# DLRM tower: two extra one-hot-looked-up tables in the second half, a trimmed interaction matmul, and a split of the transpose evacuation between ScalarE and VectorE

A Trainium2 kernel in raw Bass, reviewed for correctness before it was run.

## The reference

~~~python
import numpy as np
import jax
import jax.numpy as jnp
def _softmax(x, axis=-1):
    return jax.nn.softmax(x, axis=axis)
def _gelu(x):
    return jax.nn.gelu(x, approximate=True)
def _silu(x):
    return jax.nn.silu(x)
def _sigmoid(x):
    return jax.nn.sigmoid(x)
def _layernorm(x, axis=-1, eps=1e-05):
    m = jnp.mean(x, axis=axis, keepdims=True)
    v = jnp.var(x, axis=axis, keepdims=True)
    return (x - m) / jnp.sqrt(v + eps)
def _scatter_add(tgt, idx, src, axis=0):
    return tgt.at[idx].add(src)
def _segment_sum(src, seg, n):
    return jax.ops.segment_sum(src, seg, n)
kernel_name = 'mk_dlrm_tower_d1_rec_r8_fac55b'
def setup_inputs(seed: int=0):
    np.random.seed(seed)
    _w = jnp.asarray
    def _rec_inputs():
        import jax
        import jax.numpy as jnp
        _tk = jax.random.key(seed)
        ids = jnp.stack([jax.random.randint(jax.random.fold_in(_tk, 200 + f), (512,), 0, v, jnp.int32) for f, v in enumerate([12500, 1250, 125000, 1250, 12500, 12500, 1000, 1250, 1250, 1250, 12500, 1250, 1000, 1000, 1250, 12500, 1250, 1000, 12500, 1250, 1000, 1250, 1000, 1250, 1000, 12500])], axis=1)
        tbl_0 = 0.05 * jax.random.normal(jax.random.fold_in(_tk, 500 + 0), (12500, 128), jnp.float32)
        tbl_1 = 0.05 * jax.random.normal(jax.random.fold_in(_tk, 500 + 1), (1250, 128), jnp.float32)
        tbl_2 = 0.05 * jax.random.normal(jax.random.fold_in(_tk, 500 + 2), (125000, 128), jnp.float32)
        tbl_3 = 0.05 * jax.random.normal(jax.random.fold_in(_tk, 500 + 3), (1250, 128), jnp.float32)
        tbl_4 = 0.05 * jax.random.normal(jax.random.fold_in(_tk, 500 + 4), (12500, 128), jnp.float32)
        tbl_5 = 0.05 * jax.random.normal(jax.random.fold_in(_tk, 500 + 5), (12500, 128), jnp.float32)
        tbl_6 = 0.05 * jax.random.normal(jax.random.fold_in(_tk, 500 + 6), (1000, 128), jnp.float32)
        tbl_7 = 0.05 * jax.random.normal(jax.random.fold_in(_tk, 500 + 7), (1250, 128), jnp.float32)
        tbl_8 = 0.05 * jax.random.normal(jax.random.fold_in(_tk, 500 + 8), (1250, 128), jnp.float32)
        tbl_9 = 0.05 * jax.random.normal(jax.random.fold_in(_tk, 500 + 9), (1250, 128), jnp.float32)
        tbl_10 = 0.05 * jax.random.normal(jax.random.fold_in(_tk, 500 + 10), (12500, 128), jnp.float32)
        tbl_11 = 0.05 * jax.random.normal(jax.random.fold_in(_tk, 500 + 11), (1250, 128), jnp.float32)
        tbl_12 = 0.05 * jax.random.normal(jax.random.fold_in(_tk, 500 + 12), (1000, 128), jnp.float32)
        tbl_13 = 0.05 * jax.random.normal(jax.random.fold_in(_tk, 500 + 13), (1000, 128), jnp.float32)
        tbl_14 = 0.05 * jax.random.normal(jax.random.fold_in(_tk, 500 + 14), (1250, 128), jnp.float32)
        tbl_15 = 0.05 * jax.random.normal(jax.random.fold_in(_tk, 500 + 15), (12500, 128), jnp.float32)
        tbl_16 = 0.05 * jax.random.normal(jax.random.fold_in(_tk, 500 + 16), (1250, 128), jnp.float32)
        tbl_17 = 0.05 * jax.random.normal(jax.random.fold_in(_tk, 500 + 17), (1000, 128), jnp.float32)
        tbl_18 = 0.05 * jax.random.normal(jax.random.fold_in(_tk, 500 + 18), (12500, 128), jnp.float32)
        tbl_19 = 0.05 * jax.random.normal(jax.random.fold_in(_tk, 500 + 19), (1250, 128), jnp.float32)
        tbl_20 = 0.05 * jax.random.normal(jax.random.fold_in(_tk, 500 + 20), (1000, 128), jnp.float32)
        tbl_21 = 0.05 * jax.random.normal(jax.random.fold_in(_tk, 500 + 21), (1250, 128), jnp.float32)
        tbl_22 = 0.05 * jax.random.normal(jax.random.fold_in(_tk, 500 + 22), (1000, 128), jnp.float32)
        tbl_23 = 0.05 * jax.random.normal(jax.random.fold_in(_tk, 500 + 23), (1250, 128), jnp.float32)
        tbl_24 = 0.05 * jax.random.normal(jax.random.fold_in(_tk, 500 + 24), (1000, 128), jnp.float32)
        tbl_25 = 0.05 * jax.random.normal(jax.random.fold_in(_tk, 500 + 25), (12500, 128), jnp.float32)
        _rk = jax.random.fold_in(_tk, 7)
        r_dense_features = -0.000520686 + 1.00062 * jax.random.normal(jax.random.fold_in(_rk, 101), (512, 128), jnp.float32)
        W_top1 = 0.0405887 * jax.random.normal(jax.random.fold_in(_tk, 801), (607, 512), jnp.float32)
        W_top2 = 0.0441942 * jax.random.normal(jax.random.fold_in(_tk, 802), (512, 256), jnp.float32)
        W_top3 = 0.0625 * jax.random.normal(jax.random.fold_in(_tk, 803), (256, 1), jnp.float32)
        b_top1 = jnp.zeros((512,), jnp.float32)
        b_top2 = jnp.zeros((256,), jnp.float32)
        return (r_dense_features, ids, tbl_0, tbl_1, tbl_2, tbl_3, tbl_4, tbl_5, tbl_6, tbl_7, tbl_8, tbl_9, tbl_10, tbl_11, tbl_12, tbl_13, tbl_14, tbl_15, tbl_16, tbl_17, tbl_18, tbl_19, tbl_20, tbl_21, tbl_22, tbl_23, tbl_24, tbl_25, W_top1, b_top1, W_top2, b_top2, W_top3)
    r_dense_features, ids, tbl_0, tbl_1, tbl_2, tbl_3, tbl_4, tbl_5, tbl_6, tbl_7, tbl_8, tbl_9, tbl_10, tbl_11, tbl_12, tbl_13, tbl_14, tbl_15, tbl_16, tbl_17, tbl_18, tbl_19, tbl_20, tbl_21, tbl_22, tbl_23, tbl_24, tbl_25, W_top1, b_top1, W_top2, b_top2, W_top3 = _rec_inputs()
    def _L0_rec_setup():
        import jax, jax.numpy as jnp
        import numpy as np
        F = 26
        N = F + 1
        _TRIU_I, _TRIU_J = np.triu_indices(N, k=1)
        key = jax.random.key(seed)
        k1, k2 = jax.random.split(key)
        B, D = (2048, 128)
        dense_features = jax.random.normal(k1, (B, D), dtype=jnp.float32)
        sparse_features = jax.random.normal(k2, (B, F, D), dtype=jnp.float32)
        return {'dense_features': dense_features, 'sparse_features': sparse_features}
    _L0_rec_all = _L0_rec_setup()
    _L0_rec_in = {k: v for k, v in _L0_rec_all.items() if k in ()}
    del _L0_rec_all
    return {'r_dense_features': r_dense_features, 'ids': ids, 'tbl_0': tbl_0, 'tbl_1': tbl_1, 'tbl_2': tbl_2, 'tbl_3': tbl_3, 'tbl_4': tbl_4, 'tbl_5': tbl_5, 'tbl_6': tbl_6, 'tbl_7': tbl_7, 'tbl_8': tbl_8, 'tbl_9': tbl_9, 'tbl_10': tbl_10, 'tbl_11': tbl_11, 'tbl_12': tbl_12, 'tbl_13': tbl_13, 'tbl_14': tbl_14, 'tbl_15': tbl_15, 'tbl_16': tbl_16, 'tbl_17': tbl_17, 'tbl_18': tbl_18, 'tbl_19': tbl_19, 'tbl_20': tbl_20, 'tbl_21': tbl_21, 'tbl_22': tbl_22, 'tbl_23': tbl_23, 'tbl_24': tbl_24, 'tbl_25': tbl_25, 'W_top1': W_top1, 'b_top1': b_top1, 'W_top2': W_top2, 'b_top2': b_top2, 'W_top3': W_top3}
def reference(r_dense_features, ids, tbl_0, tbl_1, tbl_2, tbl_3, tbl_4, tbl_5, tbl_6, tbl_7, tbl_8, tbl_9, tbl_10, tbl_11, tbl_12, tbl_13, tbl_14, tbl_15, tbl_16, tbl_17, tbl_18, tbl_19, tbl_20, tbl_21, tbl_22, tbl_23, tbl_24, tbl_25, W_top1, b_top1, W_top2, b_top2, W_top3):
    import jax
    import jax.numpy as jnp
    def _L0_rec_ref(dense_features, sparse_features):
        import jax, jax.numpy as jnp
        import numpy as np
        F = 26
        N = F + 1
        _TRIU_I, _TRIU_J = np.triu_indices(N, k=1)
        combined = jnp.concatenate([dense_features[:, None, :], sparse_features], axis=1)
        interactions = jnp.einsum('bnd,bmd->bnm', combined, combined)
        interactions_flat = interactions[:, _TRIU_I, _TRIU_J]
        return jnp.concatenate([dense_features, interactions_flat], axis=1)
    e = jnp.stack([tbl_0[ids[:, 0]], tbl_1[ids[:, 1]], tbl_2[ids[:, 2]], tbl_3[ids[:, 3]], tbl_4[ids[:, 4]], tbl_5[ids[:, 5]], tbl_6[ids[:, 6]], tbl_7[ids[:, 7]], tbl_8[ids[:, 8]], tbl_9[ids[:, 9]], tbl_10[ids[:, 10]], tbl_11[ids[:, 11]], tbl_12[ids[:, 12]], tbl_13[ids[:, 13]], tbl_14[ids[:, 14]], tbl_15[ids[:, 15]], tbl_16[ids[:, 16]], tbl_17[ids[:, 17]], tbl_18[ids[:, 18]], tbl_19[ids[:, 19]], tbl_20[ids[:, 20]], tbl_21[ids[:, 21]], tbl_22[ids[:, 22]], tbl_23[ids[:, 23]], tbl_24[ids[:, 24]], tbl_25[ids[:, 25]]], axis=1)
    z = _L0_rec_ref(r_dense_features, e)
    z = z.reshape(z.shape[0], -1)
    h = jnp.concatenate([z, r_dense_features], axis=1)
    h = jnp.maximum(h @ W_top1 + b_top1, 0.0)
    h = jnp.maximum(h @ W_top2 + b_top2, 0.0)
    y = h @ W_top3
    return y
_drawn_inputs = setup_inputs
def setup_inputs(seed=0):
    import zlib
    import numpy as np
    out = dict(_drawn_inputs(seed))
    spreads = {'b_top1': (0.0, 0.1), 'b_top2': (0.0, 0.1)}
    factors = {}
    for name, (base, spread) in spreads.items():
        noise = np.random.default_rng([zlib.crc32(name.encode()), seed]).standard_normal(out[name].shape)
        drawn = base * np.exp(spread * noise) if base else spread * noise
        out[name] = jnp.asarray(drawn.astype(out[name].dtype))
    for name, factor in factors.items():
        out[name] = (out[name] * factor).astype(out[name].dtype)
    return out
~~~

## The kernel before

This version passed the check below.

~~~python
from contextlib import ExitStack
import concourse.bass as bass
from concourse import mybir
P = 128
ALU = mybir.AluOpType
ACT = mybir.ActivationFunctionType
F32 = mybir.dt.float32
F32R = mybir.dt.float32r
I32 = mybir.dt.int32
Q = 4
QP = P // Q
LINE = 4
SAMPLES = 4
SLOT = P
PARTS = 4
CHUNKS = 8
DVE_CHUNKS = (3, 6)
PICKED = (5, 6)
SPREAD = 4
RAW = 2
def dlrm_tower(nc, dense, ids, ids_by_table, tables, W1, b1, W2, b2, W3, out):
    B, D = dense.shape
    F = len(tables)
    N = F + 1
    H1 = W1.shape[1]
    H2 = W2.shape[1]
    TILES = B // P
    M1, M2 = H1 // P, H2 // P
    GROUPS = P // SAMPLES // PARTS
    HB = P // PARTS
    fit = [f for f in range(F) if tables[f].shape[0] <= CHUNKS * P and tables[f].shape[0] % CHUNKS == 0]
    A0, A = PICKED
    picked = fit[-A0:] + fit[-A:-A0]
    K = tables[picked[0]].shape[0] // CHUNKS
    assert all(tables[f].shape[0] == K * CHUNKS for f in picked)
    gathered_tables = [[f for f in range(F) if f not in picked[:n]] for n in PICKED]
    lines = []
    for t in range(TILES):
        features = [1 + f for f in gathered_tables[t * 2 // TILES]]
        first = LINE - 1 if t == 0 else LINE
        lines += [(t, features[:first])]
        lines += [(t, features[i:i + LINE]) for i in range(first, len(features), LINE)]
    assert TILES == LINE
    def line_of(t, i):
        return next(k for k in range(len(lines)) if lines[k][0] == t and 1 + gathered_tables[t * 2 // TILES][i] in lines[k][1])
    def lines_of(tiles):
        return sum(t < tiles for t, _ in lines)
    COPIES = 2
    AT = COPIES
    COLS = N - 1
    T4 = (COLS - COPIES) // Q
    assert D == P and N + COPIES <= QP and T4 * Q == COLS - COPIES
    assert W1.shape[0] == 2 * D + N * (N - 1) // 2
    def first_pair_row(j):
        return D + j * N - j * (j + 1) // 2
    def runs(features):
        found, i = [], 0
        while i < len(features):
            step = features[i + 1] - features[i] if i + 1 < len(features) else 1
            n = 1
            while i + n < len(features) and features[i + n] == features[i] + n * step:
                n += 1
            if n == 2 and step > 1 and i + 2 < len(features):
                n, step = 1, 1
            found.append((i, features[i], step, n))
            i += n
        return found
    HALF = B // 2
    picks = [(0, a) for a in range(A0)] + [(1, a) for a in range(A)]
    splits = {i: a for i, (h, a) in enumerate(picks) if h == 0 or a >= A0}
    TURN_AT = (0, 1, 3, 4)
    EARLY = 7
    def first_phase():
        line = 0
        for i in range(EARLY):
            yield "pick", i
            if i == 0:
                yield "turn_dense", 0
            if i in TURN_AT:
                yield "turn", line
                line += 1
        while line < lines_of(1):
            yield "turn", line
            line += 1
    def later_phases():
        line, pick = lines_of(1), EARLY
        for t in range(TILES):
            parts = [("interact", PARTS * t + i) for i in range(PARTS)]
            before = [("layer3", t - 1)] if t else []
            after = [("layer3", t)] if t == TILES - 1 else []
            first = ["pick"] if t == 0 else []
            work = [parts[0], *before, *first, parts[1], "pick", "turn", parts[2], "pick", "turn", parts[3],
                    "turn", ("layer1_low", t), "turn", ("layer1_high", t), "turn", "turn", ("layer2", t), *after]
            for w in work:
                if w == "pick":
                    if pick < len(picks) and (t > 0 or pick not in splits):
                        yield "pick", pick
                        pick += 1
                elif w == "turn":
                    if line < min(lines_of(t + 2), len(lines)):
                        yield "turn", line
                        line += 1
                else:
                    yield w
            assert line == min(lines_of(t + 2), len(lines))
    order = [*first_phase(), *later_phases()]
    def before(what, work):
        return sum(w == what for w, _ in order[:order.index(work)])
    pick_copied_by = ["act" if i % 2 else "dve" for i in range(len(picks))]
    with ExitStack() as ctx:
        def sb(name, shape, dt=F32):
            return ctx.enter_context(nc.sbuf_tensor(name, shape, dt))
        def psum(name, shape):
            return ctx.enter_context(nc.psum_tensor(name, shape, F32))
        def sem(name):
            return ctx.enter_context(nc.semaphore(name))
        ids_sb = sb("ids_sb", [P, TILES, F], I32)
        ids_spread = sb("ids_spread", [P, SPREAD, HALF], I32)
        dense_sb = sb("dense_sb", [P, TILES, D])
        rows = sb("rows", [P, 2, F - A0, D])
        raw = sb("raw", [K, RAW, CHUNKS, D])
        high = sb("high", [K, A, CHUNKS, D], F32R)
        low = sb("low", [K, A, CHUNKS, D], F32R)
        onehot = sb("onehot", [K, 2, CHUNKS, HALF], F32R)
        row_of = sb("row_of", [K, CHUNKS])
        minus_row_of = sb("minus_row_of", [K, CHUNKS])
        turned = sb("turned", [P, TILES, P, QP])
        pairs = sb("pairs", [P, T4, P])
        ident = sb("ident", [P, P])
        zero = sb("zero", [P, 1])
        w_pairs = sb("w_pairs", [P, T4, H1])
        w_dense = sb("w_dense", [P, 2, H1])
        w2 = sb("w2", [P, M1, H2])
        w3 = sb("w3", [P, M2])
        bias1 = sb("bias1", [P, M1])
        bias2 = sb("bias2", [P, M2])
        h1 = sb("h1", [P, M1, P])
        h2 = sb("h2", [P, M2, P])
        y = sb("y", [1, B])
        ps_turn = [psum(f"ps_turn{i}", [P, LINE, P]) for i in range(2)]
        ps_pairs = [psum(f"ps_pairs{i}", [P, GROUPS, SLOT]) for i in range(2)]
        ps_mlp = [psum(f"ps_mlp{i}", [P, LINE, P]) for i in range(2)]
        ps_h1 = [ps_mlp[0][:, 0, :], ps_mlp[0][:, 1, :], ps_mlp[1][:, 0, :], ps_pairs[0][:, 0, :]]
        ps_picked = [ps[:, 0:HALF // P, :] for ps in ps_mlp]
        ids0_loaded = sem("ids0_loaded")
        ids_loaded = sem("ids_loaded")
        dense_loaded = sem("dense_loaded")
        ident_zeroed = sem("ident_zeroed")
        constants_ready = sem("constants_ready")
        zero_ready = sem("zero_ready")
        gathered = [sem(f"gathered_{k}") for k in range(len(lines))]
        raw_loaded = [sem(f"raw_loaded_{i}") for i in range(RAW)]
        w_pairs_zeroed = sem("w_pairs_zeroed")
        w_pairs_loaded = sem("w_pairs_loaded")
        w_dense_loaded = sem("w_dense_loaded")
        w_dense_summed = sem("w_dense_summed")
        w2_loaded = sem("w2_loaded")
        small_loaded = sem("small_loaded")
        pads_zeroed = sem("pads_zeroed")
        ids_ready = [sem(f"ids_ready_{i}") for i in range(SPREAD)]
        high_ready = sem("high_ready")
        low_ready = sem("low_ready")
        onehot_dve = sem("onehot_dve")
        distance_act = sem("distance_act")
        onehot_act = sem("onehot_act")
        picked_ps = sem("picked_ps")
        picked_act = sem("picked_act")
        picked_dve = sem("picked_dve")
        turned_ps = sem("turned_ps")
        turned_sb = sem("turned_sb")
        pairs_ps = sem("pairs_ps")
        step0_act = sem("step0_act")
        step0_dve = sem("step0_dve")
        pairs_act = sem("pairs_act")
        pairs_dve = sem("pairs_dve")
        h1_ps = sem("h1_ps")
        h1_act = sem("h1_act")
        h1_dve = sem("h1_dve")
        h2_ps = sem("h2_ps")
        h2_act = sem("h2_act")
        h2_dve = sem("h2_dve")
        y_ps = sem("y_ps")
        y_ready = sem("y_ready")
        y_stored = sem("y_stored")
        def wait_picks(eng, n):
            for who, copied in (("act", picked_act), ("dve", picked_dve)):
                if who in pick_copied_by[:n]:
                    eng.wait_ge(copied, pick_copied_by[:n].count(who))
        def copy_turned(copy, k):
            t, features = lines[k]
            for i, f, step, n in runs(features):
                last = copy(turned[:, t, :, AT + f:AT + f + step * (n - 1) + 1:step],
                            ps_turn[(k + 1) % 2][:, i:i + n, :].rearrange("d n b -> d b n"))
            for c in range(COPIES):
                f = N - COPIES + c
                if f in features:
                    last = copy(turned[:, t, :, c], ps_turn[(k + 1) % 2][:, features.index(f), :])
            return last
        def copy_picked(copy, i):
            h, a = picks[i]
            f = 1 + picked[a]
            tiles = slice(h * HALF // P, (h + 1) * HALF // P)
            last = copy(turned[:, tiles, :, AT + f], ps_picked[i % 2])
            if f >= N - COPIES:
                last = copy(turned[:, tiles, :, f - (N - COPIES)], ps_picked[i % 2])
            return last
        def copy_pairs(copy, u, s, q):
            c = s * COLS + q
            b0 = u % PARTS * HB + s
            return copy(pairs[QP * q:QP * q + QP, :, b0:b0 + SAMPLES * (GROUPS - 1) + 1:SAMPLES]
                        .rearrange("i t g -> i g t"),
                        ps_pairs[u % 2][QP * s:QP * s + QP, :, c:c + Q * (T4 - 1) + 1:Q])
        def copy_last_pairs(copy, u, s):
            c = s * COLS + COLS - COPIES
            b0 = u % PARTS * HB + s
            return copy(pairs[0:COPIES, 0:COPIES, b0:b0 + SAMPLES * (GROUPS - 1) + 1:SAMPLES]
                        .rearrange("i t g -> i g t"),
                        ps_pairs[u % 2][QP * s:QP * s + COPIES, :, c:c + COPIES])
        block = ctx.enter_context(nc.Block())
        @block.sync
        def _(sp):
            def spread_ids(i):
                if i >= SPREAD:
                    sp.wait_ge(onehot_dve, 2 * (i - SPREAD + 1))
                    sp.wait_ge(distance_act, i - SPREAD + 1)
                h, a = picks[i]
                f = picked[a]
                sp.dma_start(ids_spread[:, i % SPREAD, :],
                             ids_by_table[f:f + 1, h * HALF:(h + 1) * HALF].to_broadcast([P, HALF]),
                             ).then_inc(ids_ready[i % SPREAD], 16)
            def load_raw(a):
                if a >= RAW:
                    sp.wait_ge(low_ready, a - RAW + 1)
                whole = K // 16 * 16
                table = tables[picked[a]].rearrange("(p c) d -> p c d", c=CHUNKS)
                for p0, p1 in ((0, whole), (whole, K)):
                    sp.dma_start(raw[p0:p1, a % RAW, :, :], table[p0:p1]).then_inc(raw_loaded[a % RAW], 16)
            sp.dma_start(ids_sb[:, 0, :], ids[0:P, :]).then_inc(ids0_loaded, 16)
            spread_ids(0)
            load_raw(0)
            sp.dma_start(ids_sb[:, 1:TILES, :],
                         ids[P:B, :].rearrange("(t p) f -> p t f", p=P)).then_inc(ids_loaded, 16)
            load_raw(1)
            spread_ids(1)
            sp.dma_start(dense_sb[:, :, :], dense.rearrange("(t p) d -> p t d", p=P)).then_inc(dense_loaded, 16)
            spread_ids(2)
            for a in range(RAW, A0):
                load_raw(a)
                spread_ids(a + 1)
            sp.dma_start(w_dense[:, 0, :], W1[0:D, :]).then_inc(w_dense_loaded, 16)
            sp.dma_start(w_dense[:, 1, :], W1[W1.shape[0] - D:W1.shape[0], :]).then_inc(w_dense_loaded, 16)
            sp.dma_start(w2[:, :, :], W2.rearrange("(k p) n -> p k n", p=P)).then_inc(w2_loaded, 16)
            sp.wait_ge(w_pairs_zeroed, 1)
            for j in range(COLS - COPIES):
                q, t4 = j % Q, j // Q
                r = first_pair_row(j)
                sp.dma_start(w_pairs[QP * q + AT + j + 1:QP * q + AT + N, t4, :],
                             W1[r:r + N - 1 - j, :]).then_inc(w_pairs_loaded, 16)
                if j % 4 == 0 and A0 + 1 + j // 4 < len(picks):
                    spread_ids(A0 + 1 + j // 4)
                    if A0 + j // 4 < A:
                        load_raw(A0 + j // 4)
            for c in range(COPIES):
                r = first_pair_row(COLS - COPIES + c)
                sp.dma_start(w_pairs[c:COPIES, c, :], W1[r:r + COPIES - c, :]).then_inc(w_pairs_loaded, 16)
            with nc.allow_non_contiguous_dma(reason="biases and the last weights, one value per partition"):
                sp.dma_start(bias1[:, :], b1.rearrange("(m p) -> p m", p=P)).then_inc(small_loaded, 16)
                sp.dma_start(bias2[:, :], b2.rearrange("(m p) -> p m", p=P)).then_inc(small_loaded, 16)
                sp.dma_start(w3[:, :], W3.rearrange("(m p) o -> p (m o)", p=P)).then_inc(small_loaded, 16)
            sp.wait_ge(y_ready, TILES)
            sp.dma_start(out.rearrange("b o -> o b"), y[:, :]).then_inc(y_stored, 16)
            sp.wait_ge(y_stored, 16)
        @block.gpsimd
        def _(pool):
            nc.gpsimd.memset(ident[:, :], 0.0).then_inc(ident_zeroed, 1)
            pool.wait_ge(ident_zeroed, 1)
            nc.gpsimd.affine_select(out=ident[:, :], in_=ident[:, :], compare_op=ALU.not_equal, fill=1.0,
                                    base=0, pattern=[[-1, P]], channel_multiplier=1).then_inc(constants_ready, 1)
            nc.gpsimd.iota(row_of[:, :], [[1, CHUNKS]], base=0, channel_multiplier=CHUNKS,
                           allow_small_or_imprecise_dtypes=True).then_inc(constants_ready, 1)
            nc.gpsimd.iota(minus_row_of[:, :], [[-1, CHUNKS]], base=0, channel_multiplier=-CHUNKS,
                           allow_small_or_imprecise_dtypes=True).then_inc(constants_ready, 1)
            for t in range(TILES):
                if t == 0:
                    pool.wait_ge(ids0_loaded, 16)
                if t == 1:
                    pool.wait_ge(ids_loaded, 16)
                if t >= 2:
                    pool.wait_ge(turned_ps, 1 + lines_of(t - 1))
                for i, f in enumerate(gathered_tables[t * 2 // TILES]):
                    pool.indirect_dma_start(
                        rows[:, t % 2, i, :], None, tables[f],
                        bass.IndirectOffsetOnAxis(ids_sb[:, t, f:f + 1], 0),
                    ).then_inc(gathered[line_of(t, i)], 16)
        @block.tensor
        def _(pe):
            def pick(i):
                h, a = picks[i]
                pe.wait_ge(high_ready, a + 1)
                pe.wait_ge(low_ready, a + 1)
                if n_layers := before("layer3", ("pick", i)):
                    pe.wait_ge(y_ready, n_layers)
                if i >= 2:
                    wait_picks(pe, i - 1)
                for c in range(CHUNKS):
                    if c == 0:
                        pe.wait_ge(onehot_dve, 2 * i + 1)
                    elif c == DVE_CHUNKS[0]:
                        pe.wait_ge(onehot_dve, 2 * i + 2)
                    elif c == DVE_CHUNKS[1]:
                        pe.wait_ge(onehot_act, i + 1)
                    for part in (high, low):
                        mm = pe.matmul(ps_picked[i % 2].rearrange("d t b -> d (t b)"), part[:, a, c, :],
                                       onehot[:, i % 2, c, :],
                                       start=(c == 0 and part is high), stop=(c == CHUNKS - 1 and part is low))
                mm.then_inc(picked_ps, 1)
            def turn_dense():
                pe.wait_ge(constants_ready, 1)
                pe.wait_ge(dense_loaded, 16)
                for t in range(TILES):
                    mm = pe.transpose(ps_turn[0][:, t, :], dense_sb[:, t, :], ident[:, :])
                mm.then_inc(turned_ps, 1)
            def turn(k):
                t, features = lines[k]
                pe.wait_ge(gathered[k], 16 * len(features))
                if k >= 1:
                    pe.wait_ge(turned_sb, k)
                for i, f in enumerate(features):
                    mm = pe.transpose(ps_turn[(k + 1) % 2][:, i, :],
                                      rows[:, t % 2, gathered_tables[t * 2 // TILES].index(f - 1), :], ident[:, :])
                mm.then_inc(turned_ps, 1)
            def interact(u):
                t, part = divmod(u, PARTS)
                if part == 0:
                    if t == 0:
                        pe.wait_ge(pads_zeroed, 1)
                    if t % (TILES // 2) == 0:
                        wait_picks(pe, len(picks) if t else A0)
                    pe.wait_ge(turned_sb, 1 + lines_of(t + 1))
                if u >= 2:
                    pe.wait_ge(pairs_act, u - 1)
                    pe.wait_ge(pairs_dve, u - 1)
                for g in range(GROUPS):
                    b0 = part * HB + SAMPLES * g
                    four = turned[:, t, b0:b0 + SAMPLES, :]
                    mm = pe.matmul(ps_pairs[u % 2][:, g, 0:SAMPLES * COLS], four.rearrange("d s n -> d (s n)"),
                                   four[:, :, AT:AT + COLS], start=True, stop=True)
                mm.then_inc(pairs_ps, 1)
            def layer1_low(t):
                if t == 0:
                    pe.wait_ge(w_dense_summed, 1)
                else:
                    pe.wait_ge(y_ready, t)
                wait_picks(pe, before("pick", ("layer1_low", t)))
                for m in range(M1):
                    if m == M1 - 1:
                        pe.wait_ge(pairs_act, PARTS * t + PARTS - 1)
                        pe.wait_ge(pairs_dve, PARTS * t + PARTS - 1)
                    pe.matmul(ps_h1[m], w_dense[:, 0, m * P:m * P + P], turned[:, t, :, AT],
                              start=(m != 1), stop=False, skip_group_check=True)
                if t == 0:
                    pe.wait_ge(w_pairs_loaded, 16 * COLS)
                pe.wait_ge(pairs_act, PARTS * (t + 1))
                pe.wait_ge(pairs_dve, PARTS * (t + 1))
                for m in range(0, M1 // 2):
                    layer1_pairs(m)
            def layer1_pairs(m):
                for t4 in range(T4):
                    mm = pe.matmul(ps_h1[m], w_pairs[:, t4, m * P:m * P + P], pairs[:, t4, :],
                                   start=False, stop=(t4 == T4 - 1), skip_group_check=True)
                if m > 0:
                    mm.then_inc(h1_ps, 1)
            def layer2(t):
                if t == 0:
                    pe.wait_ge(w2_loaded, 16)
                pe.wait_ge(h1_act, 2 * t + 1)
                for m in range(M2):
                    for k in range(M1):
                        if m == 0 and k == M1 - 2:
                            pe.wait_ge(h1_dve, t + 1)
                        if m == 0 and k == M1 - 1:
                            pe.wait_ge(h1_act, 2 * t + 2)
                        mm = pe.matmul(ps_mlp[m][:, 2, :], w2[:, k, m * P:m * P + P], h1[:, k, :],
                                       start=(k == 0), stop=(k == M1 - 1))
                    mm.then_inc(h2_ps, 1)
            def layer3(t):
                if t == 0:
                    pe.wait_ge(small_loaded, 48)
                pe.wait_ge(h2_act, t + 1)
                for k in range(M2):
                    if k == 1:
                        pe.wait_ge(h2_dve, t + 1)
                    mm = pe.matmul(ps_mlp[0][0:1, 3, :], w3[:, k:k + 1], h2[:, k, :],
                                   start=(k == 0), stop=(k == M2 - 1))
                mm.then_inc(y_ps, 1)
            for what, n in order:
                if what == "turn_dense":
                    turn_dense()
                elif what == "pick":
                    pick(n)
                elif what == "turn":
                    turn(n)
                elif what == "interact":
                    interact(n)
                elif what == "layer1_low":
                    layer1_low(n)
                elif what == "layer1_high":
                    for m in range(M1 // 2, M1):
                        layer1_pairs(m)
                elif what == "layer2":
                    layer2(n)
                else:
                    layer3(n)
        @block.scalar
        def _(act):
            def copy(dst, src):
                return nc.scalar.activation(dst, src, ACT.Copy)
            def split_high(a):
                act.wait_ge(raw_loaded[a % RAW], 32 * (a // RAW + 1))
                copy(high[:, a, :, :], raw[:, a % RAW, :, :]).then_inc(high_ready, 1)
            def onehot_rest(i):
                act.wait_ge(ids_ready[i % SPREAD], 16 * (i // SPREAD + 1))
                if i >= 2:
                    act.wait_ge(picked_ps, i - 1)
                for c in range(DVE_CHUNKS[1], CHUNKS):
                    last = nc.scalar.activation(onehot[:, i % 2, c, :], ids_spread[0:K, i % SPREAD, :],
                                                ACT.Abs, bias=minus_row_of[:, c:c + 1])
                last.then_inc(distance_act, 1)
                act.wait_ge(distance_act, i + 1)
                part = onehot[:, i % 2, DVE_CHUNKS[1]:CHUNKS, :]
                nc.scalar.activation(part, part.bitcast(F32), ACT.Relu, bias=1.0, scale=-1.0).then_inc(onehot_act, 1)
            act.wait_ge(zero_ready, 1)
            pads = turned[:, :, :, AT + N:QP].rearrange("d t b n -> d (t b) n")
            copy(pads, zero[:, :].unsqueeze(2).to_broadcast(list(pads.shape))).then_inc(pads_zeroed, 1)
            split_high(0)
            act.wait_ge(constants_ready, 3)
            onehot_rest(0)
            split_high(1)
            for what, n in order:
                if what == "turn_dense":
                    act.wait_ge(turned_ps, 1)
                    copy(turned[:, :, :, AT], ps_turn[0][:, :, :]).then_inc(turned_sb, 1)
                elif what == "pick":
                    if n + 2 in splits and n + 2 < A0:
                        split_high(splits[n + 2])
                    if n + 1 < len(picks) and n + 1 != EARLY:
                        onehot_rest(n + 1)
                    if pick_copied_by[n] == "act":
                        act.wait_ge(picked_ps, n + 1)
                        copy_picked(copy, n).then_inc(picked_act, 1)
                elif what == "turn":
                    act.wait_ge(turned_ps, n + 2)
                    copy_turned(copy, n).then_inc(turned_sb, 1)
                    if n + 1 == lines_of(1):
                        onehot_rest(EARLY)
                elif what == "interact":
                    act.wait_ge(pairs_ps, n + 1)
                    for s in range(0, SAMPLES // 2):
                        last = copy_pairs(copy, n, s, 0)
                    last.then_inc(step0_act, 1)
                    for s in range(0, SAMPLES // 2):
                        for q in range(1, Q):
                            copy_pairs(copy, n, s, q)
                    act.wait_ge(step0_act, n + 1)
                    for s in range(0, SAMPLES // 2):
                        last = copy_last_pairs(copy, n, s)
                    last.then_inc(pairs_act, 1)
                elif what == "layer1_low" and n == 0:
                    for a in range(A0, A):
                        split_high(a)
                elif what == "layer1_high":
                    if n == 0:
                        act.wait_ge(small_loaded, 48)
                    for ms, made in (((0, 1), 1), ((3,), 3)):
                        act.wait_ge(h1_ps, 3 * n + made)
                        for m in ms:
                            last = nc.scalar.activation(h1[:, m, :], ps_h1[m], ACT.Relu, bias=bias1[:, m:m + 1])
                        last.then_inc(h1_act, 1)
                elif what == "layer2":
                    act.wait_ge(h2_ps, M2 * n + 1)
                    nc.scalar.activation(h2[:, 0, :], ps_mlp[0][:, 2, :], ACT.Relu,
                                         bias=bias2[:, 0:1]).then_inc(h2_act, 1)
        @block.vector
        def _(dve):
            def copy(dst, src):
                return nc.vector.tensor_copy(dst, src)
            def split_low(a):
                dve.wait_ge(high_ready, a + 1)
                nc.vector.tensor_tensor(low[:, a, :, :], raw[:, a % RAW, :, :], high[:, a, :, :].bitcast(F32),
                                        ALU.subtract).then_inc(low_ready, 1)
            def onehot_first(i):
                dve.wait_ge(ids_ready[i % SPREAD], 16 * (i // SPREAD + 1))
                if i >= 2:
                    dve.wait_ge(picked_ps, i - 1)
                c0 = 0
                for c1 in DVE_CHUNKS:
                    n = [K, c1 - c0, HALF]
                    nc.vector.tensor_tensor(onehot[:, i % 2, c0:c1, :],
                                            ids_spread[0:K, i % SPREAD, :].unsqueeze(1).to_broadcast(n),
                                            row_of[:, c0:c1].unsqueeze(2).to_broadcast(n),
                                            ALU.is_equal).then_inc(onehot_dve, 1)
                    c0 = c1
            nc.vector.memset(zero[:, :], 0.0).then_inc(zero_ready, 1)
            nc.vector.memset(w_pairs[:, :, :], 0.0).then_inc(w_pairs_zeroed, 1)
            dve.wait_ge(constants_ready, 3)
            onehot_first(0)
            split_low(0)
            for what, n in order:
                if what == "pick":
                    if n + 1 in splits and n + 1 < A0:
                        split_low(splits[n + 1])
                    if n + 1 < len(picks):
                        onehot_first(n + 1)
                    if pick_copied_by[n] == "dve":
                        dve.wait_ge(picked_ps, n + 1)
                        copy_picked(copy, n).then_inc(picked_dve, 1)
                    if n == EARLY - 1:
                        dve.wait_ge(w_dense_loaded, 32)
                        nc.vector.tensor_tensor(w_dense[:, 0, :], w_dense[:, 0, :], w_dense[:, 1, :],
                                                ALU.add).then_inc(w_dense_summed, 1)
                elif what == "interact":
                    dve.wait_ge(pairs_ps, n + 1)
                    for s in range(SAMPLES // 2, SAMPLES):
                        last = copy_pairs(copy, n, s, 0)
                    last.then_inc(step0_dve, 1)
                    for s in range(SAMPLES // 2, SAMPLES):
                        for q in range(1, Q):
                            copy_pairs(copy, n, s, q)
                    dve.wait_ge(step0_dve, n + 1)
                    for s in range(SAMPLES // 2, SAMPLES):
                        last = copy_last_pairs(copy, n, s)
                    last.then_inc(pairs_dve, 1)
                elif what == "layer1_low" and n == 0:
                    for a in range(A0, A):
                        split_low(a)
                elif what == "layer1_high":
                    if n == 0:
                        dve.wait_ge(small_loaded, 48)
                    dve.wait_ge(h1_ps, 3 * n + 2)
                    nc.vector.tensor_scalar(h1[:, 2, :], ps_h1[2], bias1[:, 2:3], 0.0,
                                            ALU.add, ALU.max).then_inc(h1_dve, 1)
                elif what == "layer2":
                    dve.wait_ge(h2_ps, M2 * n + 2)
                    nc.vector.tensor_scalar(h2[:, 1, :], ps_mlp[1][:, 2, :], bias2[:, 1:2], 0.0,
                                            ALU.add, ALU.max).then_inc(h2_dve, 1)
                elif what == "layer3":
                    dve.wait_ge(y_ps, n + 1)
                    copy(y[:, n * P:n * P + P], ps_mlp[0][0:1, 3, :]).then_inc(y_ready, 1)
_TABLES = 26
_INS = (["r_dense_features", "ids"] + [f"tbl_{i}" for i in range(_TABLES)]
        + ["W_top1", "b_top1", "W_top2", "b_top2", "W_top3"])
def kernel(**inputs):
    import numpy as _np
    import concourse.bacc as _bacc
    from concourse import mybir as _mybir
    from concourse.bass_utils import run_bass_kernel_spmd as _run
    nc = _bacc.Bacc("TRN2", target_bir_lowering=False, num_devices=1)
    arrays, args = {}, {}
    for name in _INS:
        a = _np.ascontiguousarray(inputs[name])
        arrays[f"in_{name}_dram"] = a
        args[name] = nc.dram_tensor(f"in_{name}_dram", a.shape, _mybir.dt.from_np(a.dtype), kind="ExternalInput").ap()
    a = _np.ascontiguousarray(_np.asarray(inputs["ids"]).T)
    arrays["in_ids_by_table_dram"] = a
    args["ids_by_table"] = nc.dram_tensor("in_ids_by_table_dram", a.shape, _mybir.dt.from_np(a.dtype),
                                          kind="ExternalInput").ap()
    out = nc.dram_tensor("out_dram", (inputs["ids"].shape[0], 1), _mybir.dt.float32, kind="ExternalOutput").ap()
    dlrm_tower(nc, args["r_dense_features"], args["ids"], args["ids_by_table"], [args[f"tbl_{i}"] for i in range(_TABLES)],
               args["W_top1"], args["b_top1"], args["W_top2"], args["b_top2"], args["W_top3"], out)
    r = _run(nc, [arrays], core_ids=[0])
    return r.results[0]["out_dram"]
~~~

## The change

The second half of the batch now takes seven of the 1000-row tables through the one-hot matmul instead of six, which removes more indirect gathers. The pick schedule moves with it: eight picks come before the first interaction, and the two late tables are picked during the second tile. The interaction matmul drops the last sample's three pad columns, so it writes 125 rows, and `pairs` is zeroed once so that its unwritten pad rows stay defined. VectorE takes over the last transposed line of the first tile from ScalarE, with its own semaphore, and the `w_dense` sum moves next to that copy.

~~~diff
--- before.py
+++ after.py
@@ -14,9 +14,9 @@
 SLOT = P
 PARTS = 4
 CHUNKS = 8
 DVE_CHUNKS = (3, 6)
-PICKED = (5, 6)
+PICKED = (5, 7)
 SPREAD = 4
 RAW = 2
 def dlrm_tower(nc, dense, ids, ids_by_table, tables, W1, b1, W2, b2, W3, out):
     B, D = dense.shape
@@ -46,8 +46,9 @@
     def lines_of(tiles):
         return sum(t < tiles for t, _ in lines)
     COPIES = 2
     AT = COPIES
+    ROWS = (SAMPLES - 1) * QP + AT + N
     COLS = N - 1
     T4 = (COLS - COPIES) // Q
     assert D == P and N + COPIES <= QP and T4 * Q == COLS - COPIES
     assert W1.shape[0] == 2 * D + N * (N - 1) // 2
@@ -68,9 +69,9 @@
     HALF = B // 2
     picks = [(0, a) for a in range(A0)] + [(1, a) for a in range(A)]
     splits = {i: a for i, (h, a) in enumerate(picks) if h == 0 or a >= A0}
     TURN_AT = (0, 1, 3, 4)
-    EARLY = 7
+    EARLY = 8
     def first_phase():
         line = 0
         for i in range(EARLY):
             yield "pick", i
@@ -105,8 +106,9 @@
             assert line == min(lines_of(t + 2), len(lines))
     order = [*first_phase(), *later_phases()]
     def before(what, work):
         return sum(w == what for w, _ in order[:order.index(work)])
+    LAST_LINE = lines_of(1) - 1
     pick_copied_by = ["act" if i % 2 else "dve" for i in range(len(picks))]
     with ExitStack() as ctx:
         def sb(name, shape, dt=F32):
             return ctx.enter_context(nc.sbuf_tensor(name, shape, dt))
@@ -149,8 +151,9 @@
         constants_ready = sem("constants_ready")
         zero_ready = sem("zero_ready")
         gathered = [sem(f"gathered_{k}") for k in range(len(lines))]
         raw_loaded = [sem(f"raw_loaded_{i}") for i in range(RAW)]
+        pairs_zeroed = sem("pairs_zeroed")
         w_pairs_zeroed = sem("w_pairs_zeroed")
         w_pairs_loaded = sem("w_pairs_loaded")
         w_dense_loaded = sem("w_dense_loaded")
         w_dense_summed = sem("w_dense_summed")
@@ -166,9 +169,10 @@
         picked_ps = sem("picked_ps")
         picked_act = sem("picked_act")
         picked_dve = sem("picked_dve")
         turned_ps = sem("turned_ps")
-        turned_sb = sem("turned_sb")
+        turned_act = sem("turned_act")
+        turned_dve = sem("turned_dve")
         pairs_ps = sem("pairs_ps")
         step0_act = sem("step0_act")
         step0_dve = sem("step0_dve")
         pairs_act = sem("pairs_act")
@@ -185,8 +189,12 @@
         def wait_picks(eng, n):
             for who, copied in (("act", picked_act), ("dve", picked_dve)):
                 if who in pick_copied_by[:n]:
                     eng.wait_ge(copied, pick_copied_by[:n].count(who))
+        def wait_lines(eng, n):
+            eng.wait_ge(turned_act, 1 + n - (n > LAST_LINE))
+            if n > LAST_LINE:
+                eng.wait_ge(turned_dve, 1)
         def copy_turned(copy, k):
             t, features = lines[k]
             for i, f, step, n in runs(features):
                 last = copy(turned[:, t, :, AT + f:AT + f + step * (n - 1) + 1:step],
@@ -206,11 +214,12 @@
             return last
         def copy_pairs(copy, u, s, q):
             c = s * COLS + q
             b0 = u % PARTS * HB + s
-            return copy(pairs[QP * q:QP * q + QP, :, b0:b0 + SAMPLES * (GROUPS - 1) + 1:SAMPLES]
+            n = QP if s < SAMPLES - 1 else AT + N
+            return copy(pairs[QP * q:QP * q + n, :, b0:b0 + SAMPLES * (GROUPS - 1) + 1:SAMPLES]
                         .rearrange("i t g -> i g t"),
-                        ps_pairs[u % 2][QP * s:QP * s + QP, :, c:c + Q * (T4 - 1) + 1:Q])
+                        ps_pairs[u % 2][QP * s:QP * s + n, :, c:c + Q * (T4 - 1) + 1:Q])
         def copy_last_pairs(copy, u, s):
             c = s * COLS + COLS - COPIES
             b0 = u % PARTS * HB + s
             return copy(pairs[0:COPIES, 0:COPIES, b0:b0 + SAMPLES * (GROUPS - 1) + 1:SAMPLES]
@@ -323,9 +332,9 @@
             def turn(k):
                 t, features = lines[k]
                 pe.wait_ge(gathered[k], 16 * len(features))
                 if k >= 1:
-                    pe.wait_ge(turned_sb, k)
+                    wait_lines(pe, k - 1)
                 for i, f in enumerate(features):
                     mm = pe.transpose(ps_turn[(k + 1) % 2][:, i, :],
                                       rows[:, t % 2, gathered_tables[t * 2 // TILES].index(f - 1), :], ident[:, :])
                 mm.then_inc(turned_ps, 1)
@@ -335,16 +344,17 @@
                     if t == 0:
                         pe.wait_ge(pads_zeroed, 1)
                     if t % (TILES // 2) == 0:
                         wait_picks(pe, len(picks) if t else A0)
-                    pe.wait_ge(turned_sb, 1 + lines_of(t + 1))
+                    wait_lines(pe, lines_of(t + 1))
                 if u >= 2:
                     pe.wait_ge(pairs_act, u - 1)
                     pe.wait_ge(pairs_dve, u - 1)
                 for g in range(GROUPS):
                     b0 = part * HB + SAMPLES * g
                     four = turned[:, t, b0:b0 + SAMPLES, :]
-                    mm = pe.matmul(ps_pairs[u % 2][:, g, 0:SAMPLES * COLS], four.rearrange("d s n -> d (s n)"),
+                    mm = pe.matmul(ps_pairs[u % 2][0:ROWS, g, 0:SAMPLES * COLS],
+                                   four.rearrange("d s n -> d (s n)")[:, 0:ROWS],
                                    four[:, :, AT:AT + COLS], start=True, stop=True)
                 mm.then_inc(pairs_ps, 1)
             def layer1_low(t):
                 if t == 0:
@@ -431,16 +441,17 @@
                 nc.scalar.activation(part, part.bitcast(F32), ACT.Relu, bias=1.0, scale=-1.0).then_inc(onehot_act, 1)
             act.wait_ge(zero_ready, 1)
             pads = turned[:, :, :, AT + N:QP].rearrange("d t b n -> d (t b) n")
             copy(pads, zero[:, :].unsqueeze(2).to_broadcast(list(pads.shape))).then_inc(pads_zeroed, 1)
+            copy(pairs[:, :, :], zero[:, :].unsqueeze(2).to_broadcast([P, T4, P])).then_inc(pairs_zeroed, 1)
             split_high(0)
             act.wait_ge(constants_ready, 3)
             onehot_rest(0)
             split_high(1)
             for what, n in order:
                 if what == "turn_dense":
                     act.wait_ge(turned_ps, 1)
-                    copy(turned[:, :, :, AT], ps_turn[0][:, :, :]).then_inc(turned_sb, 1)
+                    copy(turned[:, :, :, AT], ps_turn[0][:, :, :]).then_inc(turned_act, 1)
                 elif what == "pick":
                     if n + 2 in splits and n + 2 < A0:
                         split_high(splits[n + 2])
                     if n + 1 < len(picks) and n + 1 != EARLY:
@@ -448,13 +459,15 @@
                     if pick_copied_by[n] == "act":
                         act.wait_ge(picked_ps, n + 1)
                         copy_picked(copy, n).then_inc(picked_act, 1)
                 elif what == "turn":
-                    act.wait_ge(turned_ps, n + 2)
-                    copy_turned(copy, n).then_inc(turned_sb, 1)
-                    if n + 1 == lines_of(1):
+                    if n != LAST_LINE:
+                        act.wait_ge(turned_ps, n + 2)
+                        copy_turned(copy, n).then_inc(turned_act, 1)
+                    if n == LAST_LINE - 1:
                         onehot_rest(EARLY)
                 elif what == "interact":
+                    act.wait_ge(pairs_zeroed, 1)
                     act.wait_ge(pairs_ps, n + 1)
                     for s in range(0, SAMPLES // 2):
                         last = copy_pairs(copy, n, s, 0)
                     last.then_inc(step0_act, 1)
@@ -513,13 +526,16 @@
                         onehot_first(n + 1)
                     if pick_copied_by[n] == "dve":
                         dve.wait_ge(picked_ps, n + 1)
                         copy_picked(copy, n).then_inc(picked_dve, 1)
-                    if n == EARLY - 1:
-                        dve.wait_ge(w_dense_loaded, 32)
-                        nc.vector.tensor_tensor(w_dense[:, 0, :], w_dense[:, 0, :], w_dense[:, 1, :],
-                                                ALU.add).then_inc(w_dense_summed, 1)
+                elif what == "turn" and n == LAST_LINE:
+                    dve.wait_ge(turned_ps, n + 2)
+                    copy_turned(copy, n).then_inc(turned_dve, 1)
+                    dve.wait_ge(w_dense_loaded, 32)
+                    nc.vector.tensor_tensor(w_dense[:, 0, :], w_dense[:, 0, :], w_dense[:, 1, :],
+                                            ALU.add).then_inc(w_dense_summed, 1)
                 elif what == "interact":
+                    dve.wait_ge(pairs_zeroed, 1)
                     dve.wait_ge(pairs_ps, n + 1)
                     for s in range(SAMPLES // 2, SAMPLES):
                         last = copy_pairs(copy, n, s, 0)
                     last.then_inc(step0_dve, 1)
~~~

## The check

The check is the build for the chip, then a run in the instruction-level simulator with its race detector on. The run must end, and the outputs must be finite and agree with the reference within bounds. The ways it can end:

A. it passes
B. a data race: two accesses to the same memory (SBUF, PSUM or DRAM) that nothing orders, a PSUM bank conflict among them
C. a semaphore race: a wait that different increments can meet, or an increment or clear that is not ordered with a wait and can change what the wait sees
D. deadlock or hang: instructions wait on each other for ever, whether the build finds the cycle, the simulator stops, or the run times out
E. NaN or inf turns up in an output or on the way
F. wrong values: finite, but they differ from the reference by more than the check allows
G. a read of memory that was never written or still holds another tile's data, or an access out of bounds
H. the build refuses the kernel: no space, an operand or instruction that the hardware rules do not allow, or a check of the builder such as low-precision accumulation
I. the chip stops the program with an error

## The review, before the run

**Tables and schedule.** The 1000-row tables are 6, 12, 13, 17, 20, 22 and 24, so `picked` is [13,17,20,22,24,6,12] and K = 125. The gathered lists have 21 and 19 entries. Lines per tile are 6, 6, 5, 5, giving `lines_of` = 6, 12, 17, 22 and `LAST_LINE` = 5. There are 12 picks, and `splits` adds 10→5 and 11→6. Picks 0–7 are early and 8–9 fall in tile 0. The third slot of tile 0 is refused because pick 10 is in `splits`. Picks 10 and 11 fall in tile 1, after `layer1_low` 0 has split both tables. The closing assert on `line` holds for every tile.

**The split semaphore, the place that deserves the least trust.** ScalarE increments `turned_act` for the dense turn and 21 lines, 22 in all. VectorE increments `turned_dve` once.
- `wait_lines(n)` asks for 1+n up to n = 5. Beyond that it asks for n, plus `turned_dve` ≥ 1. The interaction waits are therefore 6, 12, 17 and 22, all reachable and exact.
- Line 7 reuses `ps_turn[0]` after line 5. It calls `wait_lines(pe, 6)`, which includes the VectorE copy.
- Line 6 uses `ps_turn[1]` and needs line 4, so `turned_act` ≥ 6 is right.
- VectorE waits `turned_ps` ≥ 7, the dense turn plus lines 0–5.
- Each `ps_turn` is one bank, so VectorE on line 5 and ScalarE on neighbouring lines never share a bank.
- Line 5 holds features [24, 26]. `runs` gives one step-2 run, and the duplicate of 26 goes to column 1.

**Moved one-hot.** `onehot_rest(EARLY)` now runs after line 4 on ScalarE, following pick 7. The one-hot order stays 0…11, so the `distance_act` ≥ i+1 waits match. Pick 8 finds its one-hot ready before interaction 0 finishes.

**SP queue.** `spread_ids(6..11)` fit the six j%4 positions. `spread_ids(11)` waits `onehot_dve` ≥ 16 and `distance_act` ≥ 8, both met in the first phase. `load_raw(5)` and `load_raw(6)` wait `low_ready` ≥ 4 and ≥ 5, which are the last users of their slots. `raw_loaded` reaches 96 for a=5 and 128 for a=6, as `split_high` expects. None of these waits depends on `w_pairs`, so no cycle forms.

**PSUM for the new pick.** Pick 11 writes `ps_mlp[1]`. PE has already passed `h2_dve` in layer3 0, and pick 11 also waits `y_ready` ≥ 1. `layer1_low(1)` waits for all 12 pick copies, six per engine. `interact(8)` waits for the same.

**Trimmed interaction.** `ROWS` = 96+29 = 125. Sample 3 copies 29 rows from 96:125, so these copies never read rows 125–127 of PSUM. Its destination rows 29–31 in each block keep the zero from `copy(pairs[:, :, :], zero...)`. Both copying engines wait `pairs_zeroed` before writing, and PE reaches `pairs` only through `pairs_act` and `pairs_dve`. The pad rows meet zeroed rows of `w_pairs`. `ps_h1[3]` aliases `ps_pairs[0]`, but its first matmul has `start=True` over 128 partitions, so the three skipped rows are overwritten. The Trainium skill's PSUM page says that such a start clears the whole bank on the quadrants written.

**`w_dense` sum.** It still waits `w_dense_loaded` ≥ 32, and layer1 0 still waits `w_dense_summed`. SP queued those loads before any wait on `w_pairs`.

**Space.** `high` and `low` grow by 4 KiB each. The sum is about 204,900 bytes per partition. The Trainium skill's SBUF page gives about 208 KiB usable, so it fits. The eight PSUM banks are unchanged.

**Numerics.** The lookup still uses the high/low split against an exact one-hot. The remaining arithmetic is unchanged apart from rows multiplied by zero.

No suspicion remains open. The residual risk lies in a builder rule or a detector granularity that the code does not show.

A 0.90, B 0.03, C 0.01, D 0.02, E 0.005, F 0.015, G 0.01, H 0.01, I 0.00

Forecast: A

## The result

The version passed the check.

## An earlier try

An earlier version of this change was refused by the build:

~~~text
AssertionError: ran out of SBUF while allocating tensor y (dt.float32[1, 512]); need 2048B, have 1792B (base=227552, top=229344)
  line 584, in kernel: dlrm_tower(nc, args["r_dense_features"], args["ids"], args["ids_by_table"], [args[f"tbl_{i}"] for i in range(_TABLES)],
  line 141, in dlrm_tower: y = sb("y", [1, B])
  line 114, in sb: return ctx.enter_context(nc.sbuf_tensor(name, shape, dt))
~~~

From that version to this one:

~~~diff
--- before.py
+++ after.py
@@ -15,7 +15,7 @@
 PARTS = 4
 CHUNKS = 8
 DVE_CHUNKS = (3, 6)
-PICKED = (5, 8)
+PICKED = (5, 7)
 SPREAD = 4
 RAW = 2
 def dlrm_tower(nc, dense, ids, ids_by_table, tables, W1, b1, W2, b2, W3, out):
@@ -70,7 +70,7 @@
     picks = [(0, a) for a in range(A0)] + [(1, a) for a in range(A)]
     splits = {i: a for i, (h, a) in enumerate(picks) if h == 0 or a >= A0}
     TURN_AT = (0, 1, 3, 4)
-    EARLY = 7
+    EARLY = 8
     def first_phase():
         line = 0
         for i in range(EARLY):
~~~

## Why

The run shows that the version passes. What follows is reading, except for the space limit, which a build decided.

**Space.** The earlier try had `PICKED = (5, 8)` and the build refused it at `y`: "need 2048B, have 1792B (base=227552, top=229344)". `high` and `low` are each `[K, A, CHUNKS, D]` in four bytes, so one step of A costs 4096 bytes in each, 8192 together. With A = 7 the base should drop to 219360. That leaves 9984 bytes for the 2048 of `y`, and the passing build agrees.

The step from that try to this version also changed `EARLY`, from 7 to 8, so the runs do not show whether `EARLY = 7` works with `(5, 7)`. Eight tables would have met further trouble (not run). Only seven tables have 1000 rows, so `picked[7]` does not exist. The SP loop also has just six `j % 4 == 0` positions, enough for `spread_ids(6)` to `spread_ids(11)` and no more.

**Two engines emptying `ps_turn`.** VectorE copies line 5 and ScalarE copies the rest. Each has its own semaphore, joined by `eng.wait_ge(turned_act, 1 + n - (n > LAST_LINE))` and the wait on `turned_dve`.
- Line 6 writes `ps_turn[1]`. It waits for `turned_act` at 6, which covers the dense turn and lines 0 to 4.
- Line 7 writes `ps_turn[0]`, which line 5 used. It waits for `turned_act` at 6 and `turned_dve` at 1.
- The four tiles' interactions wait for 6, 12, 17 and 22. ScalarE makes 22 increments in all.

Two other ways of counting show what these waits do (none run):
- **One shared counter.** The waits would no longer name whose copy they count: ScalarE's copy of line 4 and VectorE's copy of line 5 could increment in either order. In this `order`, `interact` 0 would still need all seven increments before PE reaches `turn` 6, so ScalarE's copy of line 6 could not stand in for VectorE's copy of line 5. In an order without that wait it could, and PE's `turn` 7 could overwrite a bank that VectorE was still reading.
- **No subtraction of one.** PE's `interact` 0 would wait for `turned_act` at 7. The seventh increment is ScalarE's copy of line 6, which needs PE's `turn` 6. In `order` that turn stands behind `interact` 0, so neither could proceed.

**The three trimmed rows.** `ROWS` is 125, so rows 125 to 127 of `ps_pairs` are no longer written by the interaction. `n = QP if s < SAMPLES - 1 else AT + N` keeps the copies of sample 3 to 29 rows, 96 to 124. Rows 29 to 31 of each block of `pairs` are then left alone in sample 3's columns, yet `layer1_pairs` reads all 128 partitions. The new `copy(pairs[:, :, :], ...)` from `zero` fills them. Both copying engines wait on `pairs_zeroed`, and PE comes after them through `pairs_act` and `pairs_dve`. Without the fill, `layer1_pairs` would read rows of `pairs` that were never written, whatever the zero weights in `w_pairs` (not run).

**The twelfth pick.** Pick 11 writes `ps_mlp[1]`. PE has then passed `layer3` 0, which waits `h2_dve`, and `pick` also waits `y_ready` at 1. `layer1_low` 1 waits for all twelve copies before it reuses the bank, and `interact` 8 waits for the same twelve before it reads tile 2. `raw_loaded` reaches 96 for a = 5 and 128 for a = 6, exactly as `split_high` asks.

**What stays open.** No run takes the zero fill, the second semaphore or the trim singly out of this version, so what each one is needed for rests on the code. The margin against the numerical bound is not printed, and no timing is shown.

## On a chip

No chip run is shown. PSUM contents and written-bits survive from earlier kernels, and a 125-row write also sets the bits on partitions 125 to 127, according to the Trainium skill's PSUM page; by the code, the `start=True` on `ps_h1[3]` covers those rows, but only a chip run would confirm it. The chip's numerics for the float32r lookup, and the kernel's speed there, rest on nothing shown.

## The review in hindsight

The forecast was right. Two steps decided it: counting `turned_act` and `turned_dve` through `wait_lines` for every reuse of `ps_turn`, and tracing rows 125 to 127 from the trimmed matmul through `pairs` to `w_pairs`.

The space estimate also held. About 204,900 bytes plus one more step of 8192 lands just over 208 KiB, and the build refused `PICKED = (5, 8)` for lack of 256 bytes.

Two sentences were looser than the code. "Pick 8 finds its one-hot ready before interaction 0 finishes" is a claim about timing that no line proves for PE's own matmuls. What matters is that PE waits `onehot_act` at `i + 1`, and that ScalarE issues `onehot_rest(EARLY)` ahead of its own work for `interact` 0. "None of these waits depends on `w_pairs`" passes over `sp.wait_ge(w_pairs_zeroed, 1)`, which stands before the six late `spread_ids` calls. It is harmless because VectorE issues that memset near its start, before any wait.

## What to carry to other kernels

When one trip of a copy loop moves to another engine, give that engine its own semaphore and recount every wait on the old one, on both sides of the moved trip. When a matmul's output is trimmed, follow the missing rows to every later full-width read and find the line that fills them. When a table count goes up, multiply its cost through every buffer sized by it; here one more step of A was enough to exhaust SBUF.
